# A change to a kernel

A Trainium2 kernel in raw Bass. Each change is traced through the code before it is run; then its result is given, and at the end why.

## The inputs

The reference program's inputs, by name, type and shape:

~~~text
x: float32 [2, 512, 1024]
ctx_4096: float32 [2, 1024, 1024]
g_xattn: float32 [2]
g_ffn: float32 [2]
L0_xattn_x1_scale: float32 [1]
L0_xattn_x1_zp: float32 [1]
L0_xattn_x2_scale: float32 [1]
L0_xattn_x2_zp: float32 [1]
L0_ffn_W_org: float32 [1024, 1024]
L0_ffn_lora_down: float32 [8, 1024, 64]
L0_ffn_lora_up: float32 [8, 64, 1024]
L0_ffn_lora_keys: float32 [8, 128]
L0_ffn_Wq: float32 [128, 1024]
L1_xattn_Wq: float32 [1024, 1024]
L1_xattn_Wk: float32 [1024, 256]
L1_xattn_Wv: float32 [1024, 256]
L1_xattn_Wo: float32 [1024, 1024]
L1_ffn_gate_w: float32 [1025, 3]
L1_ffn_gate_b: float32 [3]
L1_ffn_w1: float32 [3, 1024, 1024]
L1_ffn_b1: float32 [3, 1024]
L1_ffn_w2: float32 [3, 1024, 1024]
L1_ffn_b2: float32 [3, 1024]
~~~

## The kernel

This version passes the check below. Parts that the changes do not touch are left out, as marked.

~~~python
from contextlib import ExitStack
import numpy as np
import concourse.bass as bass
from concourse import mybir
F32 = mybir.dt.float32
BF16 = mybir.dt.bfloat16
I32 = mybir.dt.int32
ALU = mybir.AluOpType
ACT = mybir.ActivationFunctionType
AX = mybir.AxisListType
P = 128
B, S, D = 2, 512, 1024
SC = 1024
KT = D // P
TT = B * S // P
TB = S // P
HALF = 512
E_LORA, R_LORA, K_LORA = 8, 64, 128
ER = E_LORA * R_LORA
JT = ER // P
HEADS, KV_HEADS, HD = 32, 8, 32
REP = HEADS // KV_HEADS
KVD = KV_HEADS * HD
GROUPS = B * KV_HEADS
STEPS = REP * SC // P
EXPERTS, TOPK = 3, 2
# ... lines 27 to 29 left out
MID = 128.0
QMAX = 255.0
EPS = 1e-5
WT_LAYOUT = [("kv", 4), ("down", 4), ("org", 8), ("up", 4), ("q", 8), ("o", 8)]
N_WT = sum(n for _, n in WT_LAYOUT)
WT_AT = {name: sum(n for _, n in WT_LAYOUT[:i]) for i, (name, _) in enumerate(WT_LAYOUT)}
# ... lines 36 to 46 stand in the diff
Q_S = 4
Q_EARLY = 2
Q_TURN = 14
Q_KEYS = 3
LEAD = 20
# ... lines 52 to 58 left out
def scores_in(item):
    n, count = B * KT - Q_S, STEPS + LEAD
    return range(count * (item - Q_S) // n, count * (item - Q_S + 1) // n) if item >= Q_S else range(0)
def scores_at(step):
    return range(step + STEPS + LEAD, min(step + STEPS + LEAD + 1, GROUPS * STEPS))
def s_bank(u):
    return (0, 1, 5 if u < STEPS + LEAD else 7)[u % 3]
# ... lines 66 to 69 left out
def ds(i, n):
    return bass.ds(i * n, n)
# ... lines 72 to 75 left out
def build(nc, x, ctx_nat, ctx_t, wts, lora_q, lora_keys, scalars, gate_w, w1, b1, w2, b2, out):
    with ExitStack() as ctx:
        def sb(name, shape, dt):
            return ctx.enter_context(nc.sbuf_tensor(name, shape, dt))
        def sem(name):
            return ctx.enter_context(nc.semaphore(name))
        X = sb("X", [P, TT * D], F32)
        XTh = sb("XTh", [P, KT * TT * P], BF16)
        XTl = sb("XTl", [P, KT * TT * P], BF16)
        R = [sb(f"R{i}", [P, KT * D], BF16) for i in range(6)]
        V = sb("V", [P, B * KT * KVD], F32)
        stage_pair = sb("stage_pair", [P, 2 * D], F32)
        stage_w = [stage_pair[:, i * D:(i + 1) * D] for i in range(2)]
# ... lines 89 to 91 left out
        identb = sb("identb", [P, P], BF16)
        onesf = sb("onesf", [P, P], F32)
        onesb = sb("onesb", [P, P], BF16)
        zero = sb("zero", [P, 1], F32)
        sc = sb("sc", [P, N_SC], F32)
        rs1 = sb("rs1", [P, 1], F32)
        rs2 = sb("rs2", [P, 1], F32)
        tg = sb("tg", [P, 4], F32)
        qc = sb("qc", [P, 8], F32)
# ... lines 101 to 108 left out
        keys = sb("keys", [P, E_LORA], F32)
# ... lines 110 to 116 left out
        gwf = sb("gwf", [P, KT * EXPERTS], F32)
        gwh = sb("gwh", [P, KT * EXPERTS], BF16)
        gwl = sb("gwl", [P, KT * EXPERTS], BF16)
        b1t = sb("b1t", [P, EXPERTS * KT], F32)
# ... lines 121 to 133 left out
        kv_h, kv_l = R[0][:, 0:half_r], R[0][:, half_r:]
        down_h, down_l = R[0][:, 0:half_r], R[0][:, half_r:]
        ct_h, ct_l = R[2], R[3]
        Q2 = [R[4], R[5]]
        XQ = XTl
# ... lines 139 to 149 left out
        o_h, o_l = R[2], R[3]
# ... lines 151 to 161 left out
        eo = [xn[1][:, 0:HALF], xn[1][:, HALF:]]
        junk = V[:, 0:D // 2].bitcast(BF16)
        stage_e = stage_w + stage_c
        bank = [ctx.enter_context(nc.psum_tensor(f"bank{i}", [P, HALF], F32)) for i in range(8)]
        bank_b = [b[:, :].bitcast(BF16) for b in bank]
        k_scr = nc.dram_tensor("k_scr", [B, 2, KVD, SC], BF16, kind="Internal").ap()
        q_scr = nc.dram_tensor("q_scr", [KT, B, 2, P, S], BF16, kind="Internal").ap()
        const_in = sem("const_in")
        w_in = [sem(f"w_in{i}") for i in range(RING_E)]
# ... lines 171 to 176 stand in the diff
        madeb = sem("madeb")
        qc_step = sem("qc_step")
        tg_done = sem("tg_done")
        c_act = sem("c_act")
        c_clip = sem("c_clip")
        c_done = sem("c_done")
# ... lines 183 to 190 left out
        kv_step = sem("kv_step")
# ... lines 192 to 194 left out
        k_lo = sem("k_lo")
        v_act = sem("v_act")
        v_dve = sem("v_dve")
# ... lines 198 to 203 left out
        nat_mm = sem("nat_mm")
        x_up = sem("x_up")
# ... lines 206 to 227 left out
        s_max = sem("s_max")
# ... lines 229 to 244 left out
        o_lo = sem("o_lo")
# ... lines 246 to 266 left out
        def o_cols(g):
            b, kv = divmod(g, KV_HEADS)
            return slice(kv * D + b * S, kv * D + (b + 1) * S)
        def W1_N(s):
            return N_WT + 2 * KT * s
        def expert_in(n):
            m = n - N_WT
            i = m % RING_E
# ... lines 275 to 284 stand in the diff
                        sp.wait_ge(wt_done, n - 1)
                    sp.dma_start(stage_w[n % 2][:, :], wts[n]).then_inc(w_in[n % 2], 16)
            def load_context(count):
                for _ in range(count):
                    n = loaded[0]
                    loaded[0] += 1
                    if n >= RING:
                        sp.wait_ge(c_done, n - RING + 1)
                    kind, b, k = CHUNKS[n]
                    sp.dma_start(ring[n % RING], (ctx_t if kind == "T" else ctx_nat)[b, k]).then_inc(c_in[n % RING], 16)
# ... lines 295 to 306 stand in the diff
            load_weights(WT_AT["kv"] + 3, 1)
            for t in range(3, TT):
                load_context(1)
                load_x(t)
            def keys_out(b):
                sp.wait_ge(k_lo, 4 * (b + 1))
                for part, src in enumerate(kb[b]):
                    sp.dma_start(k_scr[b, part].rearrange("(c p) s -> p c s", c=2),
                                 src.rearrange("p (c s) -> p c s", c=2)).then_inc(k_out, 16)
            load_context(RING)
            keys_out(0)
            load_context(len(CHUNKS) - loaded[0])
            load_weights(WT_AT["down"], 2)
            sp.wait_ge(c_done, len(CHUNKS))
            sp.dma_start(LQW[:, :], lora_q).then_inc(lqw_in, 16)
            keys_out(1)
            load_weights(WT_AT["down"] + 2, 2)
            load_weights(WT_AT["org"], 8)
            load_weights(WT_AT["up"], 4)
            load_weights(WT_AT["q"], 8)
            def queries_out(b, c):
                sp.wait_ge(q_lo, KT * b + c + 1)
# ... lines 329 to 331 left out
            def keys_in(g):
                b, kv = divmod(g, KV_HEADS)
# ... lines 334 to 336 left out
            def queries_in(g):
                b, kv = divmod(g, KV_HEADS)
# ... lines 339 to 384 left out
            for s in range(SLOTS):
# ... lines 386 to 390 left out
                sp.dma_start(b2b[:, :], b2[bass.ds(e, 1), :].to_broadcast([P, D])).then_inc(b2_in, 16)
# ... lines 392 to 395 left out
            sp.wait_ge(x_out, 16 * TT)
        @block.gpsimd
        def _(pool):
            pool.memset(zero[:, :], 0.0).then_inc(made, 1)
# ... lines 400 to 404 left out
            def split(n, stage, hi, lo):
                pool.wait_ge(w_in[stage], 16 * ((n - stage) // 2 + 1) if isinstance(n, int) else 8 * n - 8 * stage + 16)
                pool.tensor_tensor(hi, stage_w[stage][:, :], zero[:, :].to_broadcast([P, D]), ALU.add).then_inc(wt_hi, 1)
                pool.wait_ge(wt_hi, n + 1)
                pool.tensor_tensor(lo, stage_w[stage][:, :], hi, ALU.subtract).then_inc(wt_done, 1)
            def split_group(name, hi, lo):
                first, count = WT_AT[name], dict(WT_LAYOUT)[name]
                with pool.Fori(0, count // 2) as i:
# ... lines 413 to 419 stand in the diff
                for t in range(b * TB, (b + 1) * TB):
                    pool.wait_ge(x_row, t + 1)
                    xt = X[:, t * D:(t + 1) * D]
                    pool.tensor_tensor(xt, xt, CB[:, b, :], ALU.add).then_inc(x_pre, 1)
            def split_down(i):
                split(WT_AT["down"] + i, i % 2, down_h[:, ds(i, D)], down_l[:, ds(i, D)])
# ... lines 426 to 430 left out
            pool.tensor_tensor(lqw_h, LQW[:, :], zero[:, :].to_broadcast([P, KT * P]), ALU.add).then_inc(lqw_hi, 1)
            pool.wait_ge(lqw_hi, 1)
            pool.tensor_tensor(lqw_l, LQW[:, :], lqw_h, ALU.subtract).then_inc(lqw_done, 1)
            split_down(2)
            split_down(3)
            split_group("org", org_h, org_l)
# ... lines 437 to 442 left out
            def stage_values(g):
                if g >= 2:
                    pool.wait_ge(pv_mm, KT * (g - 1))
                b, kv = divmod(g, KV_HEADS)
# ... lines 447 to 456 left out
            def divided_lo(g):
                cols = o_cols(g)
# ... lines 459 to 481 left out
            for g in range(GROUPS - 2, GROUPS):
                divide(g)
                divided_lo(g)
            for n in range(N_WT, N_WT + 2 * KT * SLOTS):
                hi, lo = ((w1_h, w1_l), (w2_h, w2_l))[(n - N_WT) // KT % 2]
                cols = ds((n - N_WT) % KT, D)
                if n < W1_N(1):
                    pool.wait_ge(ew_act, n - N_WT + 1)
                else:
                    pool.wait_ge(ew_hi, n - W1_N(1) + 1)
                pool.tensor_tensor(lo[:, cols], stage_e[(n - N_WT) % RING_E][:, :], hi[:, cols],
                                   ALU.subtract).then_inc(wt_done, 1)
        @block.tensor
        def _(pe):
            pe.wait_ge(madeb, 2)
            def triple(outs, ah, al, bh, bl, first, last):
                for a, bs in ((ah, bh), (ah, bl), (al, bh)):
                    for o, m in zip(outs, bs):
# ... lines 500 to 516 stand in the diff
                                       stop=False, skip_group_check=True)
# ... lines 518 to 532 stand in the diff
                    for k in range(KT):
                        mm = pe.matmul(bank[4 + h][:, :], onesb[:, :],
                                       Q2[b][:, k * D + h * HALF:k * D + (h + 1) * HALF], start=k == 0, stop=k == KT - 1)
                mm.then_inc(cs_mm, 1)
            def turn_quantised(t):
                if t >= 2:
                    pe.wait_ge(xq_t, t - 1)
                for k in range(KT):
                    mm = pe.transpose(bank_b[6 + t % 2][:, k * P:(k + 1) * P], XQ[:, t * D + k * P:t * D + (k + 1) * P],
                                      identb[:, :])
                mm.then_inc(xq_turned, 1)
            def pair(m):
                return bank[2 * (m % 2)], bank[2 * (m % 2) + 1]
            def turn_behind(n, par):
                pe.wait_ge(xn_done, TT + n + 1)
                pe.wait_ge(t_lo, 2 * n)
                for k in range(KT):
                    mm = pe.transpose(bank[4 + k // 4][:, (k % 4) * P:(k % 4 + 1) * P], xn[par][:, k * P:(k + 1) * P],
                                      identf[:, :])
                mm.then_inc(turned, 1)
            def quantised_tile(t):
# ... lines 554 to 556 left out
                for h in range(2):
                    for k in range(KT):
                        mm = pe.matmul(pair(t)[h][:, :], XTh[:, k * D + t * P:k * D + (t + 1) * P],
# ... lines 560 to 562 left out
            def lora_query(b):
                pe.wait_ge(t_lo, 2 * TB * (b + 1))
                for k in range(KT):
                    r = slice(k * D + b * S, k * D + (b + 1) * S)
                    w = slice(k * P, (k + 1) * P)
                    mm = triple([bank[LQ_BANK[b]][:, :]], lqw_h[:, w], lqw_l[:, w], [XTh[:, r]], [XTl[:, r]],
# ... lines 569 to 577 left out
            def lora_hidden(u):
                b, j = divmod(u, JT)
                for k in range(KT):
                    mm = triple([bank[H_BANK[u]][:, :]], down_h[:, k * ER + j * P:k * ER + (j + 1) * P],
# ... lines 582 to 635 left out
            def token_tile(m, t, par, w_h, w_l, lora):
                pe.wait_ge(x_up, 2 * (m - 1))
                outs = [bank[2 * par][:, :], bank[2 * par + 1][:, :]]
                for k in range(KT):
                    cols = bass.ds(k * D + t * P, P)
                    mm = triple(outs, XTh[:, cols], XTl[:, cols],
# ... lines 642 to 644 left out
                if lora:
                    if isinstance(t, int) and t == 0:
                        pe.wait_ge(h_lo, B * JT)
                    for j in range(JT):
                        cols = bass.ds(j * D + t * P, P)
                        mm = triple(outs, HT_h[:, cols], HT_l[:, cols],
# ... lines 651 to 666 left out
            def query_item(item, steps=()):
# ... lines 668 to 670 left out
                for k in range(KT):
# ... lines 672 to 677 left out
                    mm = triple([bank[Q_BANKS[item % 4]][:, :]], q_h[:, w], q_l[:, w], [XTh[:, r]], [XTl[:, r]],
# ... lines 679 to 697 left out
            def max_rows(g):
                pe.wait_ge(mx_done, g + 1)
                if g > 0:
                    pe.wait_ge(exp_done, STEPS * (g - 1) + TURN_AT - 1)
                pe.transpose(bank[turn_bank(g)][0:ROWS, 0:P], mxc[:, :], identf[:, :]).then_inc(nm_turned, 1)
            def over_keys(out_bank, weights, probs, first, last):
                for h in range(REP):
                    mm = pe.matmul(out_bank[h * HD:(h + 1) * HD, :], weights, probs[:, h * S:(h + 1) * S],
                                   start=first, stop=last)
                return mm
            def weigh(g, kt):
                pe.wait_ge(exp_done, STEPS * g + REP * (kt + 1))
# ... lines 710 to 714 left out
                          kt == KT - 1).then_inc(pv_mm, 1)
            def total(g, j):
                pe.wait_ge(ps_sum[j], 16 * (g + 1))
                if j == 0 and g > 0:
                    pe.wait_ge(sum_out, g)
# ... lines 720 to 725 stand in the diff
                    for u in scores_at(STEPS * g + t):
                        if u % STEPS == 0:
                            loaded(u // STEPS)
                        score_step(u)
                    if t == 0:
                        pe.wait_ge(row_in, 32 * (g + 1))
                    turning = g + 1 < GROUPS and t > TURN_AT
                    if turning and t == TURN_AT + 3:
                        pe.wait_ge(row_lo, g + 2)
                    elif STEPS * g + t >= 3:
                        pe.wait_ge(exp_done, STEPS * g + t - (1 if turning and t < TURN_AT + 3 else 2))
                    pe.matmul(bank[t_bank(g, t)][:, :], KS[g % 3][0:98, kt * P:(kt + 1) * P],
                              QS[g % 3][0:98, h * S:(h + 1) * S], start=True, stop=True).then_inc(st_mm, 1)
                    if g + 1 < GROUPS and t == TURN_AT:
                        max_rows(g + 1)
                    if t % 4 == 2:
                        if t > 4:
                            weigh(g, t // 4 - 1)
                        elif g > 0:
# ... lines 745 to 750 stand in the diff
                if item == Q_TURN:
                    max_rows(0)
                query_item(item, scores_in(item))
            pe.wait_ge(q_lo, B * KT)
# ... lines 755 to 771 stand in the diff
                pe.wait_ge(t_lo, 2 * (2 * TT + TB * (b + 1)))
                pe.wait_ge(rt_read, b)
                for t in range(b * TB, (b + 1) * TB):
                    for k in range(KT):
                        cols = slice(k * D + t * P, k * D + (t + 1) * P)
                        e3 = slice(k * EXPERTS, (k + 1) * EXPERTS)
                        mm = triple([bank[6][:, t * EXPERTS:(t + 1) * EXPERTS]], XTh[:, cols], XTl[:, cols],
                                    [gwh[:, e3]], [gwl[:, e3]], k == 0, k == KT - 1)
                mm.then_inc(lg_mm, 1)
# ... lines 781 to 794 stand in the diff
            for t in range(2, TB):
                output_tile(t)
                turn(t - 1)
            pe.wait_ge(o_lo, GROUPS)
            output_tile(TB)
            turn(TB - 1)
            output_tile(TB + 1)
            gate_logits(0)
            turn(TB)
            output_tile(TB + 2)
            turn(TB + 1)
            output_tile(TB + 3)
            turn(TB + 2)
            def hidden_tile(s, b, f):
                pe.wait_ge(act_done, KT * s + (f - 3))
                for k in range(KT):
                    if f == 0:
                        pe.wait_ge(wt_done, W1_N(s) + (k + 1))
                    cols = bass.ds(b * S + k * D, S)
                    w = slice(k * D + f * P, k * D + (f + 1) * P)
                    mm = triple([bank[f % 4][:, :]], w1_h[:, w], w1_l[:, w], [XTh[:, cols]], [XTl[:, cols]],
# ... lines 816 to 820 left out
            def second_layer(s):
                for i in range(TB):
# ... lines 823 to 828 left out
                    outs = [bank[4 + 2 * (i % 2)][:, :], bank[5 + 2 * (i % 2)][:, :]]
                    for f in range(KT):
# ... lines 831 to 833 left out
                        cols = slice(f * S + i * P, f * S + (i + 1) * P)
                        mm = triple(outs, HT_h[:, cols], HT_l[:, cols],
# ... lines 836 to 839 left out
            for k in range(KT):
                pe.wait_ge(wt_done, W1_N(0) + k + 1)
                for f in range(4):
                    if k == 0 and f % 2 == 0:
                        pe.wait_ge(x_up, 6 * TT - 2 + f)
                    w = slice(k * D + f * P, k * D + (f + 1) * P)
                    mm = triple([bank[f][:, :]], w1_h[:, w], w1_l[:, w], [XTh[:, k * D:k * D + S]],
                                [XTl[:, k * D:k * D + S]], k == 0, k == KT - 1)
                    if k == KT - 1:
                        mm.then_inc(a_mm, 1)
# ... lines 850 to 856 left out
            second_layer(1)
            with pe.Fori(TOPK, SLOTS) as s:
                first_layer(s, 1)
                second_layer(s)
# ... lines 861 to 868 stand in the diff
                if kind == "T":
                    if b == 1:
                        act.wait_ge(kv_step, k + 1)
                    act.activation(ct_h[:, k * D:(k + 1) * D], ring[n % RING], ACT.Copy).then_inc(c_act, 1)
                else:
                    act.activation(ring[n % RING], ring[n % RING], ACT.Identity, bias=sc[:, SC_Z2:SC_Z2 + 1],
                                   scale=rs2[:, 0:1]).then_inc(c_act, 1)
            def root(n, par):
                act.wait_ge(ln_step, 8 * n + 4)
                act.activation(lnv[par][:, 1:2], lnv[par][:, 0:1], ACT.Sqrt).then_inc(ln_sd, 1)
            def scale_x(t):
                act.wait_ge(xn_done, t + 1)
                act.activation(xn[t % 2][:, :], xn[t % 2][:, :], ACT.Identity, bias=sc[:, SC_Z1:SC_Z1 + 1],
                               scale=rs1[:, 0:1]).then_inc(xq_sc, 1)
            def row_sum(t):
                act.wait_ge(xq_done, t + 1)
                if t > 0:
                    act.wait_ge(rowq_done, t)
                act.activation(junk_q, XQ[:, t * D:(t + 1) * D], ACT.Copy, accum_out=rowq[:, t:t + 1]).then_inc(rowq_done, 1)
            def kv_out(b):
                act.wait_ge(kv_step, KT * (b + 1))
                for i in (0, 1, 2, 3, 4, 5) if b == 0 else (4, 5, 0, 1, 2, 3):
                    if i < 4:
                        act.activation(kb[b][0][:, i * HALF:(i + 1) * HALF], bank[i][:, :], ACT.Copy).then_inc(k_hi, 1)
                    else:
                        at_v = b * KT * KVD + (i - 4) * HALF
                        act.activation(V[:, at_v:at_v + HALF], bank[i][:, :], ACT.Copy).then_inc(v_act, 1)
            def add_rows(t):
                act.wait_ge(rterm_done, 1)
                act.activation(X[:, t * D:(t + 1) * D], X[:, t * D:(t + 1) * D], ACT.Identity,
                               bias=rterm[:, t:t + 1]).then_inc(x_row, 1)
            def quantised_out(t):
# ... lines 901 to 926 stand in the diff
                    act.activation(junk, xn[par][:, :], ACT.Abs, accum_out=rowabs[:, t:t + 1]).then_inc(abs_done, 1)
                before_turn()
                act.wait_ge(turned, n + 1)
                for i in range(2):
                    act.activation(xt_tile(XTh, t, i), bank[4 + i][:, :].rearrange("p (k n) -> p k n", k=4),
                                   ACT.Copy).then_inc(t_hi, 1)
            def normalise_all(n0, sums):
                with act.Fori(0, TT // 2) as i:
                    for j in range(2):
                        normalise(2 * i + (n0 + j), 2 * i + j, j, sums)
            def scale_rows(t):
                root(TT + t, t % 2)
# ... lines 939 to 995 left out
            def exp_group(g):
                for t in range(STEPS):
# ... lines 998 to 1002 left out
                    act.activation(PB[kt % 4][:, h * S:(h + 1) * S], bank[t_bank(g, t)][:, :], ACT.Exp,
                                   scale=float(HD) ** -0.5).then_inc(exp_done, 1)
                    if g + 1 < GROUPS and t == TURN_AT:
# ... lines 1006 to 1012 left out
            act.wait_ge(nat_mm, 2 * TT)
# ... lines 1014 to 1017 left out
                if item >= 4:
                    act.wait_ge(q_out[item % 4], 32 * (item // 4))
                act.activation(qb_h[:, (item % 4) * S:(item % 4 + 1) * S], bank[Q_BANKS[item % 4]][:, :],
                               ACT.Copy).then_inc(q_hi, 1)
            for g in range(GROUPS):
# ... lines 1023 to 1028 stand in the diff
                for c in range(first, first + count):
                    landed, n_landed = expert_in(N_WT + c)
                    act.wait_ge(landed, n_landed)
# ... lines 1032 to 1038 stand in the diff
            act.wait_ge(p_add, KT // 2 * GROUPS)
            for t, before, after in ((TT - 3, (0, 2), (2, 2)), (TT - 2, (4, 2), (6, 1)), (TT - 1, (7, 1), (8, 4))):
                normalise(2 * TT + t, t, t % 2, True, lambda before=before: weights_hi(*before))
                weights_hi(*after)
            reg = act.alloc_register("expert_act")
            for s in range(SLOTS):
# ... lines 1045 to 1047 left out
                for e, func in enumerate((ACT.Tanh, ACT.Gelu, ACT.Silu)):
                    with act.If_eq(reg, e):
                        for f in range(KT):
# ... lines 1051 to 1053 left out
                            act.activation(hid[:, f * S:(f + 1) * S], bank[f % 4][:, :], func,
                                           bias=b1t[:, e * KT + f:e * KT + f + 1]).then_inc(act_done, 1)
# ... lines 1056 to 1061 left out
                    for t in range(b * TB, (b + 1) * TB):
                        act.wait_ge(x_fin, 2 * (TB * s + t - b * TB + 1))
                        act.dma_start(out[t], X[:, t * D:(t + 1) * D]).then_inc(x_out, 16)
        @block.vector
        def _(dve):
# ... lines 1067 to 1088 stand in the diff
                dve.wait_ge(c_act, n + 1)
                if kind == "T":
                    dve.tensor_tensor(ct_l[:, cols], ring[n % RING], ct_h[:, cols], ALU.subtract).then_inc(c_done, 1)
                else:
# ... lines 1093 to 1103 stand in the diff
                dve.wait_ge(ln_step, 8 * n + 3)
                dve.tensor_scalar(v[:, 0:1], mv[par][:, 1:2], EPS, None, ALU.add).then_inc(ln_step, 1)
            def root_inverse(n, par):
                v = lnv[par]
                dve.wait_ge(ln_sd, n + 1)
                dve.reciprocal(v[:, 2:3], v[:, 1:2]).then_inc(ln_step, 1)
                dve.wait_ge(ln_step, 8 * n + 5)
                dve.tensor_scalar(v[:, 3:4], v[:, 2:3], v[:, 2:3], v[:, 0:1], ALU.mult, ALU.mult).then_inc(ln_step, 1)
                dve.wait_ge(ln_step, 8 * n + 6)
                dve.tensor_scalar(v[:, 4:5], v[:, 3:4], -0.5, 1.5, ALU.mult, ALU.add).then_inc(ln_step, 1)
                dve.wait_ge(ln_step, 8 * n + 7)
                dve.tensor_scalar(v[:, 5:6], v[:, 4:5], v[:, 2:3], None, ALU.mult).then_inc(ln_step, 1)
                dve.wait_ge(ln_step, 8 * n + 8)
            def apply(n, xt, par, free):
                v = lnv[par]
                root_inverse(n, par)
                free()
                dve.tensor_scalar(xn[par][:, :], xt(None), mv[par][:, 0:1], v[:, 5:6], ALU.subtract,
                                  ALU.mult).then_inc(xn_done, 1)
            def clip_round(buf, dst, clip, n, done):
                dve.tensor_scalar(buf, buf, 0.0, QMAX, ALU.max, ALU.min).then_inc(clip, 1)
                dve.wait_ge(clip, n + 1)
                dve.tensor_scalar(dst, buf, MAGIC, MAGIC + MID, ALU.add, ALU.subtract).then_inc(done, 1)
            def normalise(n, xt, par, free):
                statistics(n, xt, par)
                apply(n, xt, par, free)
            def x_tile(t):
                return lambda h: X[:, t * D:(t + 1) * D] if h is None else X[:, t * D + h * HALF:t * D + (h + 1) * HALF]
            def quantise_x(t):
# ... lines 1133 to 1161 stand in the diff
                dve.wait_ge(cs_mm, b + 1)
                for h in range(2):
                    dve.tensor_scalar(CB[:, b, h * HALF:(h + 1) * HALF], bank[4 + h][:, :], qc[:, 3:4], None,
                                      ALU.mult).then_inc(cb_done, 1)
            def lo_parts(n, t):
                for i in range(2):
                    dve.wait_ge(t_hi, 2 * n + (i + 1))
                    dve.tensor_tensor(xt_tile(XTl, t, i), bank[4 + i][:, :].rearrange("p (k n) -> p k n", k=4),
                                      xt_tile(XTh, t, i), ALU.subtract).then_inc(t_lo, 1)
            def quantised_update(t):
                dve.wait_ge(x_pre, t + 1)
                dve.wait_ge(nat_mm, t + 1)
                for h in range(2):
                    xh = X[:, t * D + h * HALF:t * D + (h + 1) * HALF]
                    dve.scalar_tensor_tensor(out=xh, in0=bank[2 * (t % 2) + h][:, :], scalar=qc[:, 6:7], in1=xh,
                                             op0=ALU.mult, op1=ALU.add).then_inc(x_up, 1)
# ... lines 1178 to 1186 stand in the diff
            def lora_mean(b):
                dve.wait_ge(lq_mm, b + 1)
                dve.tensor_reduce(lq[:, b:b + 1], bank[LQ_BANK[b]][:, :], AX.X, ALU.add).then_inc(co_step, 1)
            def lora_shares(b):
                c = [coef[0:1, i, ds(b, E_LORA)] for i in range(4)]
# ... lines 1192 to 1196 left out
                dve.tensor_scalar(c[2], s8, m, None, ALU.subtract).then_inc(co_step, 1)
                dve.wait_ge(co_exp, b + 1)
                dve.tensor_reduce(total, c[1], AX.X, ALU.add).then_inc(co_step, 1)
                dve.wait_ge(co_step, 6 * b + 4)
                dve.reciprocal(inverse, total).then_inc(co_step, 1)
                dve.wait_ge(co_step, 6 * b + 5)
                dve.tensor_scalar(c[3], c[1], inverse, None, ALU.mult).then_inc(co_step, 1)
                dve.wait_ge(bc_mm, b + 1)
                for i in range(2):
                    rows = slice(i * R_LORA, (i + 1) * R_LORA)
                    dve.tensor_copy(cvec[rows, ds(b, JT)], bank[LQ_BANK[b]][rows, E_LORA + i:2 * E_LORA:2]).then_inc(cv_done, 1)
                dve.wait_ge(cv_done, 2 * (b + 1))
            def hidden_lo(u):
                b, j = divmod(u, JT)
                cols = slice(j * D + b * S, j * D + (b + 1) * S)
# ... lines 1212 to 1253 left out
            def invert(g, quarter):
                cols = slice(quarter * S // 4, (quarter + 1) * S // 4)
# ... lines 1256 to 1283 left out
            for item in range(B * KT):
# ... lines 1285 to 1288 left out
                cols = slice((item % 4) * S, (item % 4 + 1) * S)
# ... lines 1290 to 1408 left out
            for s in range(SLOTS):
# ... lines 1410 to 1416 left out
                for f in range(KT):
                    if s > 0 and f + ahead < KT:
                        weight_hi(W1_N(s) + KT + f + ahead)
                    cols = slice(f * S, (f + 1) * S)
# ... lines 1421 to 1485 left out
~~~

## The check

Each version is built for the chip and then run in the instruction-level simulator with its race detector on. The run must end, and the outputs must be finite and agree with the reference within bounds. A version can fail by a data race, a semaphore race, a deadlock, NaN or inf, wrong values, a read of memory that it has not written, or a refusal by the build. The simulator fills memory that was never written with NaN and refuses most reads of bytes that still belong to an earlier tile.

## Change 1, to the kernel above

~~~diff
--- before.py
+++ after.py
@@ -36,11 +36,12 @@
 SC_S1, SC_Z1, SC_S2, SC_Z2, SC_GX, SC_GF, SC_GB, SC_GL = 0, 1, 2, 3, 4, 6, 8, 11
 N_SC = 14
 RING_E = 4
-CHUNKS = [("T", 0, k) for k in range(KT)] + [("T", 1, 0), ("T", 1, 1)]
+CHUNKS = [("T", 0, k) for k in range(KT)] + [("T", 1, 0), ("T", 1, 1), ("T", 1, 2)]
 for _k in range(KT):
-    CHUNKS += [("N", *divmod(2 * _k + j, KT)) for j in range(2)] + ([("T", 1, _k + 2)] if _k + 2 < KT else [])
+    CHUNKS += [("N", *divmod(2 * _k + j, KT)) for j in range(2)] + ([("T", 1, _k + 3)] if _k + 3 < KT else [])
 RING = 6
 CH0 = 2
+WARM = 60
 H_BANK = (7, 6, 7, 6, 1, 6, 7, 2)
 LQ_BANK = (6, 0)
 Q_BANKS = (6, 7, 2, 3)
@@ -171,6 +172,8 @@
         c_in = [sem(f"c_in{i}") for i in range(RING)]
         x_in = [sem(f"x_in{i}") for i in range(TT)]
         lqw_in = sem("lqw_in")
+        w_first = sem("w_first")
+        kv_first = sem("kv_first")
         wt_hi = sem("wt_hi")
         wt_done = sem("wt_done")
         made = sem("made")
@@ -275,10 +278,6 @@
             return w_in[i], 16 * (m // RING_E + 1) + (8 * N_WT if i < 2 else 0)
         @block.sync
         def _(sp):
-            sp.dma_start(sc[:, :], scalars.to_broadcast([P, N_SC])).then_inc(const_in, 16)
-            sp.dma_start(keys[:, :], lora_keys).then_inc(const_in, 16)
-            sp.dma_start(gwf[:, :], gate_w).then_inc(const_in, 16)
-            sp.dma_start(b1t[:, :], b1).then_inc(const_in, 16)
             def load_weights(first, count):
                 for n in range(first, first + count):
                     if n >= 2:
@@ -295,12 +294,19 @@
             def load_x(t):
                 sp.dma_start(X[:, t * D:(t + 1) * D], x[t]).then_inc(x_in[t], 16)
             loaded = [0]
-            load_weights(WT_AT["kv"], 1)
-            load_context(2)
+            sp.dma_start(stage_w[0][:, 0:HALF], wts[0][:, 0:HALF]).then_inc(w_first, 16)
+            load_context(1)
+            sp.dma_start(stage_w[0][:, HALF:D], wts[0][:, HALF:D]).then_inc(w_in[0], 16)
+            load_context(1)
+            load_x(0)
             load_weights(WT_AT["kv"] + 1, 1)
-            load_x(0)
-            load_context(2)
+            load_context(1)
+            sp.dma_start(sc[:, :], scalars.to_broadcast([P, N_SC])).then_inc(const_in, 16)
+            sp.dma_start(keys[:, :], lora_keys).then_inc(const_in, 16)
+            sp.dma_start(gwf[:, :], gate_w).then_inc(const_in, 16)
+            sp.dma_start(b1t[:, :], b1).then_inc(const_in, 16)
             load_x(1)
+            load_context(1)
             load_weights(WT_AT["kv"] + 2, 1)
             load_context(1)
             load_x(2)
@@ -413,7 +419,19 @@
                     for j in range(2):
                         at_col = bass.ds(i * (2 * D) + j * D, D)
                         split(first + 2 * i + j, j, hi[:, at_col], lo[:, at_col])
-            split_group("kv", kv_h, kv_l)
+            for i in range(2):
+                half = ds(i, HALF)
+                pool.wait_ge((w_first, w_in[0])[i], 16)
+                pool.tensor_tensor(kv_h[:, half], stage_w[0][:, half], zero[:, :].to_broadcast([P, HALF]),
+                                   ALU.add).then_inc((kv_first, wt_hi)[i], 1)
+                if i == 0:
+                    pool.wait_ge(kv_first, 1)
+                else:
+                    pool.wait_ge(wt_hi, 1)
+                pool.tensor_tensor(kv_l[:, half], stage_w[0][:, half], kv_h[:, half],
+                                   ALU.subtract).then_inc((kv_first, wt_done)[i], 1)
+            for n in range(1, 4):
+                split(n, n % 2, kv_h[:, ds(n, D)], kv_l[:, ds(n, D)])
             pool.wait_ge(kv_step, B * KT)
             def add_columns(b):
                 pool.wait_ge(cb_done, 2 * (b + 1))
@@ -500,17 +518,29 @@
                         mm = pe.matmul(o, a, m, start=first and a is ah and bs is bh,
                                        stop=last and a is al)
                 return mm
-            def kv_tile(k, first):
+            def kv_tile(k, first, again, begin=False):
                 def c(t, n0, n):
                     return t[:, k * D + n0:k * D + n0 + n]
                 def w(t, n0, n):
                     return t[:, k * HALF + n0:k * HALF + n0 + n]
                 for m in range(2):
+                    if again:
+                        pe.wait_ge(k_lo, 2 * (m + 1))
                     for a, r in ((kv_h, ct_h), (kv_h, ct_l), (kv_l, ct_h)):
+                        if begin and m == 0:
+                            if a is kv_l:
+                                pe.wait_ge(kv_first, 2)
+                            elif r is ct_l:
+                                pe.wait_ge(c_done, 1)
+                            else:
+                                pe.wait_ge(kv_first, 1)
+                                pe.wait_ge(c_act, 1)
                         for h in range(2):
                             mm = pe.matmul(bank[2 * m + h][:, :], w(a, m * P, P), c(r, h * HALF, HALF),
                                            start=first and a is kv_h and r is ct_h, stop=False, skip_group_check=True)
                 for t in range(KT):
+                    if again and t % 2 == 0:
+                        pe.wait_ge((v_act, v_dve)[t // 4], t // 2 % 2 + 1)
                     for a, r in ((ct_h, kv_h), (ct_h, kv_l), (ct_l, kv_h)):
                         mm = pe.matmul(bank[4 + t // 2][:, (t % 2) * KVD:(t % 2 + 1) * KVD], c(a, t * P, P),
                                        w(r, KVD, KVD), start=first and t % 2 == 0 and a is ct_h and r is kv_h,
@@ -518,15 +548,16 @@
                 return mm
             def keys_values(b):
                 for k in range(KT):
-                    if b == 0:
-                        pe.wait_ge(wt_done, k // 2 + 1)
-                    pe.wait_ge(c_done, CHUNKS.index(("T", b, k)) + 1)
-                    mm = kv_tile(k, k == 0)
+                    begin = b == 0 and k == 0
+                    if not begin:
+                        if b == 0:
+                            pe.wait_ge(wt_done, k // 2 + 1)
+                        pe.wait_ge(c_done, CHUNKS.index(("T", b, k)) + 1)
+                    mm = kv_tile(k, k == 0, b > 0 and k == 0, begin)
                     mm.then_inc(kv_step, 1)
+            for _ in range(WARM):
+                pe.matmul(bank[7][:, 0:P], identb[:, :], identb[:, :], start=True, stop=True)
             keys_values(0)
-            pe.wait_ge(k_lo, 4)
-            pe.wait_ge(v_act, 2)
-            pe.wait_ge(v_dve, 2)
             keys_values(1)
             def column_sums(b):
                 for h in range(2):
@@ -720,6 +751,30 @@
                 over_keys(bank[6], onesf[:, 0:HD], PS[2 * j], j == 0, j == 1).then_inc(one_mm, 1)
             def loaded(g):
                 pe.wait_ge(qk_in[g % 3], 96 * (g // 3 + 1))
+            def output_part(t, k, first, last):
+                outs = [bank[2 * (t % 2)][:, :], bank[2 * (t % 2) + 1][:, :]]
+                cols = slice(k * D + t * P, k * D + (t + 1) * P)
+                a = (XTh, XTh, XTl)
+                b = (o_h, o_l, o_h)
+                for n in range(first, last):
+                    h, i = n % 2, n // 2
+                    mm = pe.matmul(outs[h], a[i][:, cols], b[i][:, k * D + h * HALF:k * D + (h + 1) * HALF],
+                                   start=k == 0 and i == 0, stop=k == KT - 1 and i == 2)
+                return mm
+            def output_tile(t):
+                pe.wait_ge(x_up, 2 * (2 * TT + t - 1))
+                for k in range(KT):
+                    mm = output_part(t, k, 0, 6)
+                mm.then_inc(nat_mm, 1)
+            def output_step(n):
+                if n == 0:
+                    pe.wait_ge(wt_done, N_WT)
+                    pe.wait_ge(o_lo, KV_HEADS)
+                    pe.wait_ge(x_up, 2 * (2 * TT - 1))
+                    pe.wait_ge(s_max, STEPS * GROUPS)
+                mm = output_part(0, n // 6, n % 6, n % 6 + 1)
+                if n == 6 * KT - 1:
+                    mm.then_inc(nat_mm, 1)
             def group(g):
                 for t in range(STEPS):
                     kt, h = divmod(t, REP)
@@ -745,6 +800,8 @@
                             weigh(g - 1, KT - 1)
                     if g > 0 and t in TOTAL_AT:
                         total(g - 1, TOTAL_AT.index(t))
+                    if STEPS * g + t >= STEPS * GROUPS - 6 * KT:
+                        output_step(STEPS * g + t - (STEPS * GROUPS - 6 * KT))
             for item in range(Q_EARLY, B * KT):
                 if item == Q_S:
                     pe.wait_ge(t_lo, 4 * TT)
@@ -755,17 +812,6 @@
             pe.wait_ge(minus_row, 3)
             for g in range(GROUPS):
                 group(g)
-            def output_tile(t):
-                m = 2 * TT + t
-                pe.wait_ge(x_up, 2 * (m - 1))
-                outs = [bank[2 * (t % 2)][:, :], bank[2 * (t % 2) + 1][:, :]]
-                for k in range(KT):
-                    cols = slice(k * D + t * P, k * D + (t + 1) * P)
-                    mm = triple(outs, XTh[:, cols], XTl[:, cols],
-                                [o_h[:, k * D + h * HALF:k * D + (h + 1) * HALF] for h in range(2)],
-                                [o_l[:, k * D + h * HALF:k * D + (h + 1) * HALF] for h in range(2)],
-                                k == 0, k == KT - 1)
-                mm.then_inc(nat_mm, 1)
             def turn(t):
                 turn_behind(2 * TT + t, t % 2)
             def gate_logits(b):
@@ -781,14 +827,10 @@
                 pe.wait_ge(am_done, 4 * (b + 1))
                 pe.matmul(bank[7][:, b * 2 * TB:(b + 1) * 2 * TB], onesf[:, :],
                           AM[:, b, :, :].rearrange("p a t -> p (a t)"), start=True, stop=True).then_inc(as_mm, 1)
-            pe.wait_ge(wt_done, N_WT)
-            pe.wait_ge(o_lo, KV_HEADS)
-            pe.wait_ge(s_max, STEPS * GROUPS)
             weigh(GROUPS - 1, KT - 1)
+            output_tile(1)
             total(GROUPS - 1, 0)
-            output_tile(0)
             total(GROUPS - 1, 1)
-            output_tile(1)
             pe.wait_ge(o_out, GROUPS)
             pe.wait_ge(sum_out, GROUPS)
             turn(0)
@@ -861,8 +903,6 @@
         @block.scalar
         def _(act):
             act.sem_inc(abs_done, 1)
-            act.wait_ge(const_in, 64)
-            act.activation(tg[:, :], sc[:, SC_GX:SC_GX + 4], ACT.Tanh).then_inc(tg_done, 1)
             def chunk(n):
                 kind, b, k = CHUNKS[n]
                 act.wait_ge(c_in[n % RING], 16 * (n // RING + 1))
@@ -901,26 +941,51 @@
                 act.wait_ge(xq_turned, t + 1)
                 act.activation(per_tile(XTh)[:, :, t * P:(t + 1) * P],
                                bank_b[6 + t % 2].rearrange("p (k n) -> p k n", k=KT), ACT.Copy).then_inc(xq_t, 1)
-            act.wait_ge(qc_step, 2)
             for n in range(CH0):
                 chunk(n)
-            for t in range(TT):
+            act.wait_ge(const_in, 64)
+            act.activation(tg[:, :], sc[:, SC_GX:SC_GX + 4], ACT.Tanh).then_inc(tg_done, 1)
+            act.wait_ge(qc_step, 2)
+            for t in range(4):
                 root(t, t % 2)
                 chunk(CH0 + t)
                 scale_x(t)
                 if t > 0:
                     row_sum(t - 1)
-            row_sum(TT - 1)
+            chunk(6)
+            root(4, 0)
+            scale_x(4)
+            row_sum(3)
+            chunk(7)
+            chunk(8)
+            root(5, 1)
+            scale_x(5)
+            row_sum(4)
+            chunk(9)
             kv_out(0)
+            chunk(10)
+            root(6, 0)
+            scale_x(6)
+            row_sum(5)
+            for n in (11, 12, 13):
+                chunk(n)
+            root(7, 1)
+            scale_x(7)
+            row_sum(6)
+            chunk(14)
+            chunk(15)
+            row_sum(7)
             act.wait_ge(rowq_done, TT)
-            for i, n in enumerate(range(CH0 + TT, len(CHUNKS))):
+            chunk(16)
+            for i, n in enumerate(range(17, len(CHUNKS))):
                 chunk(n)
-                if i % 2 == 1 and 3 <= i < 3 + 2 * TT:
-                    add_rows(i // 2 - 1)
+                if i % 2 == 0:
+                    add_rows(i // 2)
             kv_out(1)
             act.wait_ge(c_done, len(CHUNKS))
-            def normalise(n, t, par, sums, before_turn=lambda: None):
-                root(n + TT, par)
+            def normalise(n, t, par, sums, before_turn=lambda: None, rooted=False):
+                if not rooted:
+                    root(n + TT, par)
                 if sums:
                     act.wait_ge(xn_done, TT + n + 1)
                     act.wait_ge(abs_done, t + 1)
@@ -1023,6 +1088,7 @@
                 exp_group(g)
             outputs_out(GROUPS - 1)
             divided_hi(GROUPS - 2)
+            root(3 * TT, 0)
             sums_out(GROUPS - 1)
             act.wait_ge(vs_done, GROUPS)
             def weights_hi(first, count):
@@ -1032,7 +1098,7 @@
                     act.activation((w1_h, w2_h)[c // KT][:, ds(c % KT, D)], stage_e[c % RING_E][:, :],
                                    ACT.Copy).then_inc(ew_act, 1)
             for t in range(TT - 3):
-                normalise(2 * TT + t, t, t % 2, True)
+                normalise(2 * TT + t, t, t % 2, True, rooted=t == 0)
                 if t == 0:
                     divided_hi(GROUPS - 1)
             act.wait_ge(pv_mm, KT * GROUPS)
@@ -1067,22 +1133,6 @@
             dve.wait_ge(made, 4)
             dve.tensor_copy(identb[:, :], identf[:, :]).then_inc(madeb, 1)
             dve.tensor_copy(onesb[:, :], onesf[:, :]).then_inc(madeb, 1)
-            dve.wait_ge(const_in, 64)
-            dve.reciprocal(rs1[:, :], sc[:, SC_S1:SC_S1 + 1]).then_inc(qc_step, 1)
-            dve.reciprocal(rs2[:, :], sc[:, SC_S2:SC_S2 + 1]).then_inc(qc_step, 1)
-            dve.tensor_copy(gwh[:, :], gwf[:, :]).then_inc(qc_step, 1)
-            dve.wait_ge(qc_step, 3)
-            dve.tensor_tensor(gwl[:, :], gwf[:, :], gwh[:, :], ALU.subtract).then_inc(qc_step, 1)
-            dve.wait_ge(tg_done, 1)
-            dve.tensor_tensor(qc[:, 0:1], sc[:, SC_S1:SC_S1 + 1], sc[:, SC_S2:SC_S2 + 1], ALU.mult).then_inc(qc_step, 1)
-            dve.tensor_scalar(qc[:, 1:2], sc[:, SC_Z1:SC_Z1 + 1], -1.0, MID, ALU.mult, ALU.add).then_inc(qc_step, 1)
-            dve.tensor_scalar(qc[:, 2:3], sc[:, SC_Z2:SC_Z2 + 1], -1.0, MID, ALU.mult, ALU.add).then_inc(qc_step, 1)
-            dve.wait_ge(qc_step, 7)
-            dve.tensor_scalar(qc[:, 6:7], qc[:, 0:1], tg[:, 0:1], None, ALU.mult).then_inc(qc_step, 1)
-            dve.tensor_scalar(qc[:, 5:6], qc[:, 1:2], float(D), None, ALU.mult).then_inc(qc_step, 1)
-            dve.wait_ge(qc_step, 9)
-            dve.tensor_tensor(qc[:, 3:4], qc[:, 6:7], qc[:, 1:2], ALU.mult).then_inc(qc_step, 1)
-            dve.tensor_tensor(qc[:, 4:5], qc[:, 6:7], qc[:, 2:3], ALU.mult).then_inc(qc_step, 1)
             def chunk(n):
                 kind, b, k = CHUNKS[n]
                 cols = slice(k * D, (k + 1) * D)
@@ -1093,11 +1143,13 @@
                     clip_round(ring[n % RING], Q2[b][:, cols], c_clip, b * KT + k, c_done)
             def carry_wait():
                 dve.memset(carrier[:, :], 0.0)
-            def statistics(n, xt, par):
+            def statistics(n, xt, par, between=lambda: None):
                 v = lnv[par]
                 carry_wait()
                 for h in range(2):
                     dve.bn_stats(stats[par][:, h, :], xt(h)).then_inc(ln_step, 1)
+                    if h == 0:
+                        between()
                 dve.wait_ge(ln_step, 8 * n + 2)
                 carry_wait()
                 dve.bn_aggr(mv[par][:, :], stats[par][:, :, :]).then_inc(ln_step, 1)
@@ -1133,29 +1185,72 @@
                 dve.wait_ge(xq_sc, t + 1)
                 clip_round(xn[t % 2][:, :], XQ[:, t * D:(t + 1) * D], xq_clip, t, xq_done)
             def kv_out(b):
-                for i in range(2):
-                    dve.wait_ge(kv_step, KT * (b + 1))
+                def values(i):
                     at_v = b * KT * KVD + (2 + i) * HALF
                     dve.tensor_copy(V[:, at_v:at_v + HALF], bank[6 + i][:, :]).then_inc(v_dve, 1)
-                for i in range(4):
+                def keys_lo(i):
                     dve.wait_ge(k_hi, 4 * b + i + 1)
                     cols = slice(i * HALF, (i + 1) * HALF)
                     dve.tensor_tensor(kb[b][1][:, cols], bank[i][:, :], kb[b][0][:, cols], ALU.subtract).then_inc(k_lo, 1)
-            for n in range(CH0):
-                chunk(n)
-            for t in range(TT):
+                dve.wait_ge(kv_step, KT * (b + 1))
+                values(0)
+                if b == 0:
+                    for i in range(4):
+                        keys_lo(i)
+                    values(1)
+                else:
+                    values(1)
+                    for i in range(4):
+                        keys_lo(i)
+            def constants():
+                dve.wait_ge(const_in, 64)
+                dve.reciprocal(rs1[:, :], sc[:, SC_S1:SC_S1 + 1]).then_inc(qc_step, 1)
+                dve.reciprocal(rs2[:, :], sc[:, SC_S2:SC_S2 + 1]).then_inc(qc_step, 1)
+                dve.tensor_copy(gwh[:, :], gwf[:, :]).then_inc(qc_step, 1)
+                dve.wait_ge(qc_step, 3)
+                dve.tensor_tensor(gwl[:, :], gwf[:, :], gwh[:, :], ALU.subtract).then_inc(qc_step, 1)
+                dve.wait_ge(tg_done, 1)
+                dve.tensor_tensor(qc[:, 0:1], sc[:, SC_S1:SC_S1 + 1], sc[:, SC_S2:SC_S2 + 1], ALU.mult).then_inc(qc_step, 1)
+                dve.tensor_scalar(qc[:, 1:2], sc[:, SC_Z1:SC_Z1 + 1], -1.0, MID, ALU.mult, ALU.add).then_inc(qc_step, 1)
+                dve.tensor_scalar(qc[:, 2:3], sc[:, SC_Z2:SC_Z2 + 1], -1.0, MID, ALU.mult, ALU.add).then_inc(qc_step, 1)
+                dve.wait_ge(qc_step, 7)
+                dve.tensor_scalar(qc[:, 6:7], qc[:, 0:1], tg[:, 0:1], None, ALU.mult).then_inc(qc_step, 1)
+                dve.tensor_scalar(qc[:, 5:6], qc[:, 1:2], float(D), None, ALU.mult).then_inc(qc_step, 1)
+                dve.wait_ge(qc_step, 9)
+                dve.tensor_tensor(qc[:, 3:4], qc[:, 6:7], qc[:, 1:2], ALU.mult).then_inc(qc_step, 1)
+                dve.tensor_tensor(qc[:, 4:5], qc[:, 6:7], qc[:, 2:3], ALU.mult).then_inc(qc_step, 1)
+            def x_step(t):
                 dve.wait_ge(x_in[t], 16)
                 statistics(t, x_tile(t), t % 2)
                 if t > 0:
                     quantise_x(t - 1)
                 apply(t, x_tile(t), t % 2, lambda: None)
+            for n in range(CH0):
+                chunk(n)
+            constants()
+            for t in range(4):
+                x_step(t)
                 chunk(CH0 + t)
-            quantise_x(TT - 1)
+            chunk(6)
+            x_step(4)
+            chunk(7)
+            chunk(8)
+            x_step(5)
+            chunk(9)
             kv_out(0)
+            chunk(10)
+            x_step(6)
+            for n in (11, 12, 13):
+                chunk(n)
+            x_step(7)
+            chunk(14)
+            quantise_x(7)
+            chunk(15)
+            chunk(16)
             dve.wait_ge(rowq_done, TT)
             dve.wait_ge(qc_step, 11)
             dve.tensor_scalar(rterm[:, :], rowq[:, :], qc[:, 5:6], qc[:, 4:5], ALU.add, ALU.mult).then_inc(rterm_done, 1)
-            for n in range(CH0 + TT, len(CHUNKS)):
+            for n in range(17, len(CHUNKS)):
                 chunk(n)
             kv_out(1)
             def column_terms(b):
@@ -1178,9 +1273,7 @@
                 dve.wait_ge(x_up, 2 * (t + 1))
                 if t >= 2:
                     dve.wait_ge(xn_done, TT + t - 1)
-                statistics(TT + t, x_tile(t), t % 2)
-                if t >= 2:
-                    lo_parts(t - 2, t - 2)
+                statistics(TT + t, x_tile(t), t % 2, lambda: lo_parts(t - 2, t - 2) if t >= 2 else None)
                 root_inverse(TT + t, t % 2)
                 v = lnv[t % 2]
                 dve.tensor_scalar(v[:, 6:7], mv[t % 2][:, 0:1], v[:, 5:6], -1.0, ALU.mult, ALU.mult).then_inc(ln_bias, 1)
~~~

### Trace

1. Hunks in order.
- CHUNKS puts ("T",1,2) early and shifts the later T chunks by one; WARM = 60 is new.
- New semaphores w_first and kv_first.
- SP: the constant DMAs move later, and wts[0] is loaded in halves (w_first, w_in[0]).
- Pool: the "kv" Fori becomes two half splits of n=0, then split(1..3).
- PE: kv_tile gets `again` and `begin` waits; 60 matmuls go into bank 7; the three waits between batches go.
- PE: output_part, output_tile and output_step appear; output tile 0 runs inside the last 48 group steps; the tail is reordered.
- Act: the tanh comes later, chunks and x tiles interleave anew, `rooted` is added, and root(3*TT,0) is hoisted.
- DVE: constants() moves, statistics gets `between`, kv_out is reordered, the loop is unrolled.

2. Chunk numbering. T(0,k) are 0..7 and T(1,0..2) are 8..10. Then come N 11,12; T3 13; N 14,15; T4 16; N 17,18; T5 19; N 20,21; T6 22; N 23,24; T7 25; N 26..31. The total is 32, as before. Act calls 0,1; 2..5; 6; 7,8; 9; 10; 11..13; 14,15; 16; 17..31. DVE calls the same sequence, so c_act and c_done follow index order. add_rows runs at i = 0,2,..,14, which gives t = 0..7: all eight rows.

3. Weight halves. wts[0] columns 0:512 serve k=0, since `w` reads k*HALF + n0. Pool at i=0 waits w_first 16, writes kv_h and raises kv_first to 1, then waits 1, writes kv_l and raises it to 2. At i=1 it waits w_in[0] 16, and wt_hi and wt_done become 1. split(1) waits w_in[1] 16 and wt_hi 2; split(2) waits w_in[0] 32; split(3) waits w_in[1] 32. w_in[0] still receives exactly 16 for n=0, so the later sums hold.
Can the n=2 DMA overwrite stage_w[0] columns 0:512 while the first subtract still reads them? It waits wt_done 1, raised by the second-half subtract. The Trainium skill's GPSIMD page has each core start the next instruction after finishing its share, and completion needs all eight cores. The earlier subtract is therefore finished.

4. PE start. `pe.wait_ge(madeb, 2)` precedes the warm-up, so identb is written. The warm matmuls use bank 7 alone with start=True; kv_tile at t=6 restarts it on the same engine. For begin, m=0: kv_h×ct_h waits kv_first 1 and c_act 1; kv_h×ct_l waits c_done 1; kv_l waits kv_first 2. The m=1 and value parts come later in program order and need nothing else from k=0. At k=1 the waits are wt_done 1 and c_done 2; at k=7, wt_done 4 and c_done 8. All bytes are covered.

5. Batch turnover, b=1, k=0. m=0 rewrites banks 0,1 after k_lo 2; m=1 banks 2,3 after k_lo 4. Each k_lo follows a k_hi of the same bank, so Act's read is covered. t=0 waits v_act 1 (bank 4), t=2 v_act 2 (bank 5), t=4 v_dve 1 (bank 6), t=6 v_dve 2 (bank 7). Act's order for b=0 is 0..5; DVE's is bank 6, keys, bank 7. The waits match bank by bank, and no two engines meet in one bank.

6. Does the new Act/DVE order deadlock?
- Constants: DVE raises qc_step to 2 after const_in 64, then waits tg_done. Act issues the tanh before waiting qc_step 2. Both do only T chunks 0,1 beforehand, which use neither sc nor rs2.
- t=0..3: root(t) waits statistics(t), chunk(2+t) precedes scale_x(t), and DVE takes chunk 2+t after apply(t). row_sum(t-1) waits quantise_x(t-1), inside x_step(t).
- Middle: Act runs 6, root 4, scale 4, row_sum 3, 7, 8, root 5; DVE runs 6, x_step 4, 7, 8, x_step 5. Act chunk 8 waits kv_step 1, chunk 9 waits 2. kv_out(0) waits 8, which needs c_done 8, already given.
- Last: Act reaches row_sum(7) after chunk 15. DVE does 14, quantise_x(7), 15, 16, and chunk 16 follows Act's rowq_done wait.
- SP: chunk 15 waits c_done 10, before DVE's kv_out(0). keys_out(0) needs k_lo 4 from kv_out(0), and chunk 16 comes after it. x[7] follows chunk 9, which waits c_done 4.
No cycle. rterm is computed after chunk 16, and add_rows(0) waits rterm_done without blocking DVE.

7. row_sum(5..7) now comes after kv_out(0) on Act and writes junk_q. Whether junk_q shares bytes with kb or V is decided in lines left out. XQ itself is XTl and is not written by kv_out's printed destinations unless kb aliases it, which is unseen too.

8. output_step. STEPS = 4*1024/128 = 32, so 512 steps; output runs at 464..511, n = 0..47. n=0: k=0, h=0, start; n=1: h=1, start; n=47: k=7, i=2, h=1, stop and nat_mm. The product order equals triple's. Banks 0,1: scores_at gives u = step+52, so the last, 511, is issued at step 459; `s_max, 512` at step 464 orders its readers. x_up 30 covers tile 14, the previous output in banks 0,1. o_lo 8 covers batch 0, which tile 0 needs. Interleaved matmuls in other banks do not clear these bits, as the PSUM page bounds a clear to one bank × quadrants. t_bank and turn_bank are left out; the rotation waits fit banks outside 0, 1 and 7, yet that is not proof.

9. Can the s_max or wt_done 36 wait at step 464 hang? max_rows(15), in group 14 at TURN_AT, already needed mx_done 16, so maxima were due about then. The "o" split's position on Pool is left out. Nothing printed makes either depend on a step after 464.

10. Tail. output_tile(1) waits x_up 32 and uses banks 2,3 after weigh(15,7), whose exp_done wait is 512, so exponent reads of those banks are over. nat_mm order stays tile 0, then 1. total(15,0) and total(15,1) follow with their own waits.

11. root(24,0) now precedes sums_out(15) on Act. It needs ln_step 196, hence tile 0's update, hence nat_mm 17 at step 511, which does not need sums_out(15) on PE. If DVE inverted group 15 before tile 0's statistics this would hang; that order is left out. `divided_hi(GROUPS - 1)` stays after normalise(16), so Act defers the last group's `divided_hi` behind tile 0. DVE doing tile 0's statistics first would fit that. rooted=True at t=0 skips exactly that root, so ln_sd stays 25.

12. statistics' `between` puts lo_parts(t-2) before the second bn_stats. root(TT+t) now also depends on t_hi 2(t-2)+2. A hang needs Act to issue t_hi of t-2 after scale_rows(t), in lines left out. The new `dve.wait_ge(ln_step, 8 * n + 2)` count is untouched, since lo_parts raises only t_lo.

13. Weighing: every printed count closes. The riskiest new access is tile 0 in banks 0,1 during the groups, closed by `pe.wait_ge(s_max, STEPS * GROUPS)`. What remains is a possible hang at the hoisted root or at lo_parts, or an unseen alias of junk_q. The forecast is a pass, with deadlock the next likeliest.

Verdict before the run: it passes the check (chance of passing: 72 in 100).

### Result

The version passed the check.

## Why change 1 passed

A near version failed with a data race:

~~~text
RaceCondition: Single-core race (core 0)
WRITE(R3) without proper synchronization with prior op READ(R3) which is PE instruction #69, but this WRITE is only synchronized with PE instructions through #0.
Prior Instruction I-1548 :  PE Matmult out=[dt.float32@bank2_set:[[512, 128], [1, 512]]] in=[dt.bfloat16@R3_set:[[8192, 128], [1, 512]], dt.bfloat16@R0_set+128:[[8192, 128], [1, 128]]] start_tensor_calc=False stop_tensor_calc=False tile_size=(128, 128) tile_position=(0, 0) 
[cut]
~~~

From that version to this one:

~~~diff
--- before.py
+++ after.py
@@ -1203,6 +1203,4 @@
                     for i in range(4):
                         keys_lo(i)
-            for n in range(CH0):
-                chunk(n)
             def constants():
                 dve.wait_ge(const_in, 64)
~~~

The easiest break is the DVE order of context chunks. For a T chunk, DVE writes `ct_l[:, cols]`, which is `R[3]`, and PE reads it in `kv_tile`. DVE's chunk has no wait on PE for that write. It waits only `dve.wait_ge(c_act, n + 1)`.

This version issues `for n in range(CH0): chunk(n)` once, before `constants()`, so column blocks 0 and 1 of batch 0 are each written once. PE's first `ct_l` read waits `pe.wait_ge(c_done, 1)`. The one later rewrite by DVE's chunk, T(1,k), is ordered through Act: `act.wait_ge(kv_step, k + 1)` comes before its c_act increment.

The near version had the same loop a second time, just after the new `kv_out`. The repeated `chunk(0)` finds c_act 1 already met and rewrites R3 with nothing behind PE, hence "only synchronized with PE instructions through #0". PE #69 fits, counting from 1: 60 warm matmuls, six for m=0, two for kv_h×ct_h at m=1, then kv_h×ct_l into bank 2 with R0 offset 128. The shown part of the message does not name the writer, but the lines that differ are only the two extra DVE chunk calls, and the version without them passed. The repeat would also have raised c_done two too far.

The rule, from the message and the code: a rewrite must be ordered after the last read. The pass settles nothing about the chip.

The trace in hindsight. The forecast was right. Step 2 decided it: the DVE calls were counted, each of 0 to 31 once and in Act's order, which is what the near version broke. Step 6 adds "Both do only T chunks 0,1 beforehand" and the kv_step waits, but uses them only against deadlock; no step names the reuse of R3. No step's reasoning is false, but step 12 calls `dve.wait_ge(ln_step, 8 * n + 2)` new: it is an unchanged context line of the diff, and only the `between` call is new. Steps 7, 8, 9, 11 and 12 leaned on left-out lines: junk_q's place, t_bank and turn_bank, the "o" split, DVE's order for group 15, and Act's t_hi order. The pass settles for the simulator that none of these races or hangs.

To carry over. When a producer's loop is moved and unrolled, list its calls and check that each index is issued exactly once, and that every second write of a buffer is ordered after its last reader.
